# Finer slicing of the per-tile term reduction on the vector engine, and a new schedule for the cross-1 matmuls and c1 split

A Trainium2 kernel in raw Bass, reviewed for correctness before it was run.

## The reference

~~~python
import numpy as np
import jax
import jax.numpy as jnp
def _softmax(x, axis=-1):
    return jax.nn.softmax(x, axis=axis)
def _gelu(x):
    return jax.nn.gelu(x, approximate=True)
def _silu(x):
    return jax.nn.silu(x)
def _sigmoid(x):
    return jax.nn.sigmoid(x)
def _layernorm(x, axis=-1, eps=1e-05):
    m = jnp.mean(x, axis=axis, keepdims=True)
    v = jnp.var(x, axis=axis, keepdims=True)
    return (x - m) / jnp.sqrt(v + eps)
def _scatter_add(tgt, idx, src, axis=0):
    return tgt.at[idx].add(src)
def _segment_sum(src, seg, n):
    return jax.ops.segment_sum(src, seg, n)
kernel_name = 'mk_dlrm_tower_d1_rec_r8_e83bab'
def setup_inputs(seed: int=0):
    np.random.seed(seed)
    _w = jnp.asarray
    def _rec_inputs():
        import jax
        import jax.numpy as jnp
        _tk = jax.random.key(seed)
        dense_ctx = jax.random.normal(jax.random.fold_in(_tk, 190), (512, 16), jnp.float32)
        ids = jnp.stack([jax.random.randint(jax.random.fold_in(_tk, 200 + f), (512,), 0, v, jnp.int32) for f, v in enumerate([1250, 125000, 1000, 1000, 1000, 125000, 1250, 12500, 125000, 1250, 1250, 1000, 1000, 1000, 1000, 12500, 1250, 125000, 12500, 12500, 12500, 12500, 1000, 125000, 125000, 12500, 12500, 1000, 1250, 1250, 12500, 1250, 1000, 1250, 1000, 125000, 1000, 125000, 1000])], axis=1)
        tbl_0 = 0.05 * jax.random.normal(jax.random.fold_in(_tk, 500 + 0), (1250, 16), jnp.float32)
        tbl_1 = 0.05 * jax.random.normal(jax.random.fold_in(_tk, 500 + 1), (125000, 16), jnp.float32)
        tbl_2 = 0.05 * jax.random.normal(jax.random.fold_in(_tk, 500 + 2), (1000, 16), jnp.float32)
        tbl_3 = 0.05 * jax.random.normal(jax.random.fold_in(_tk, 500 + 3), (1000, 16), jnp.float32)
        tbl_4 = 0.05 * jax.random.normal(jax.random.fold_in(_tk, 500 + 4), (1000, 16), jnp.float32)
        tbl_5 = 0.05 * jax.random.normal(jax.random.fold_in(_tk, 500 + 5), (125000, 16), jnp.float32)
        tbl_6 = 0.05 * jax.random.normal(jax.random.fold_in(_tk, 500 + 6), (1250, 16), jnp.float32)
        tbl_7 = 0.05 * jax.random.normal(jax.random.fold_in(_tk, 500 + 7), (12500, 16), jnp.float32)
        tbl_8 = 0.05 * jax.random.normal(jax.random.fold_in(_tk, 500 + 8), (125000, 16), jnp.float32)
        tbl_9 = 0.05 * jax.random.normal(jax.random.fold_in(_tk, 500 + 9), (1250, 16), jnp.float32)
        tbl_10 = 0.05 * jax.random.normal(jax.random.fold_in(_tk, 500 + 10), (1250, 16), jnp.float32)
        tbl_11 = 0.05 * jax.random.normal(jax.random.fold_in(_tk, 500 + 11), (1000, 16), jnp.float32)
        tbl_12 = 0.05 * jax.random.normal(jax.random.fold_in(_tk, 500 + 12), (1000, 16), jnp.float32)
        tbl_13 = 0.05 * jax.random.normal(jax.random.fold_in(_tk, 500 + 13), (1000, 16), jnp.float32)
        tbl_14 = 0.05 * jax.random.normal(jax.random.fold_in(_tk, 500 + 14), (1000, 16), jnp.float32)
        tbl_15 = 0.05 * jax.random.normal(jax.random.fold_in(_tk, 500 + 15), (12500, 16), jnp.float32)
        tbl_16 = 0.05 * jax.random.normal(jax.random.fold_in(_tk, 500 + 16), (1250, 16), jnp.float32)
        tbl_17 = 0.05 * jax.random.normal(jax.random.fold_in(_tk, 500 + 17), (125000, 16), jnp.float32)
        tbl_18 = 0.05 * jax.random.normal(jax.random.fold_in(_tk, 500 + 18), (12500, 16), jnp.float32)
        tbl_19 = 0.05 * jax.random.normal(jax.random.fold_in(_tk, 500 + 19), (12500, 16), jnp.float32)
        tbl_20 = 0.05 * jax.random.normal(jax.random.fold_in(_tk, 500 + 20), (12500, 16), jnp.float32)
        tbl_21 = 0.05 * jax.random.normal(jax.random.fold_in(_tk, 500 + 21), (12500, 16), jnp.float32)
        tbl_22 = 0.05 * jax.random.normal(jax.random.fold_in(_tk, 500 + 22), (1000, 16), jnp.float32)
        tbl_23 = 0.05 * jax.random.normal(jax.random.fold_in(_tk, 500 + 23), (125000, 16), jnp.float32)
        tbl_24 = 0.05 * jax.random.normal(jax.random.fold_in(_tk, 500 + 24), (125000, 16), jnp.float32)
        tbl_25 = 0.05 * jax.random.normal(jax.random.fold_in(_tk, 500 + 25), (12500, 16), jnp.float32)
        tbl_26 = 0.05 * jax.random.normal(jax.random.fold_in(_tk, 500 + 26), (12500, 16), jnp.float32)
        tbl_27 = 0.05 * jax.random.normal(jax.random.fold_in(_tk, 500 + 27), (1000, 16), jnp.float32)
        tbl_28 = 0.05 * jax.random.normal(jax.random.fold_in(_tk, 500 + 28), (1250, 16), jnp.float32)
        tbl_29 = 0.05 * jax.random.normal(jax.random.fold_in(_tk, 500 + 29), (1250, 16), jnp.float32)
        tbl_30 = 0.05 * jax.random.normal(jax.random.fold_in(_tk, 500 + 30), (12500, 16), jnp.float32)
        tbl_31 = 0.05 * jax.random.normal(jax.random.fold_in(_tk, 500 + 31), (1250, 16), jnp.float32)
        tbl_32 = 0.05 * jax.random.normal(jax.random.fold_in(_tk, 500 + 32), (1000, 16), jnp.float32)
        tbl_33 = 0.05 * jax.random.normal(jax.random.fold_in(_tk, 500 + 33), (1250, 16), jnp.float32)
        tbl_34 = 0.05 * jax.random.normal(jax.random.fold_in(_tk, 500 + 34), (1000, 16), jnp.float32)
        tbl_35 = 0.05 * jax.random.normal(jax.random.fold_in(_tk, 500 + 35), (125000, 16), jnp.float32)
        tbl_36 = 0.05 * jax.random.normal(jax.random.fold_in(_tk, 500 + 36), (1000, 16), jnp.float32)
        tbl_37 = 0.05 * jax.random.normal(jax.random.fold_in(_tk, 500 + 37), (125000, 16), jnp.float32)
        tbl_38 = 0.05 * jax.random.normal(jax.random.fold_in(_tk, 500 + 38), (1000, 16), jnp.float32)
        _rk = jax.random.fold_in(_tk, 7)
        W_top1 = 0.05 * jax.random.normal(jax.random.fold_in(_tk, 801), (400, 512), jnp.float32)
        W_top2 = 0.0441942 * jax.random.normal(jax.random.fold_in(_tk, 802), (512, 256), jnp.float32)
        W_top3 = 0.0625 * jax.random.normal(jax.random.fold_in(_tk, 803), (256, 1), jnp.float32)
        b_top1 = jnp.zeros((512,), jnp.float32)
        b_top2 = jnp.zeros((256,), jnp.float32)
        return (dense_ctx, ids, tbl_0, tbl_1, tbl_2, tbl_3, tbl_4, tbl_5, tbl_6, tbl_7, tbl_8, tbl_9, tbl_10, tbl_11, tbl_12, tbl_13, tbl_14, tbl_15, tbl_16, tbl_17, tbl_18, tbl_19, tbl_20, tbl_21, tbl_22, tbl_23, tbl_24, tbl_25, tbl_26, tbl_27, tbl_28, tbl_29, tbl_30, tbl_31, tbl_32, tbl_33, tbl_34, tbl_35, tbl_36, tbl_37, tbl_38, W_top1, b_top1, W_top2, b_top2, W_top3)
    dense_ctx, ids, tbl_0, tbl_1, tbl_2, tbl_3, tbl_4, tbl_5, tbl_6, tbl_7, tbl_8, tbl_9, tbl_10, tbl_11, tbl_12, tbl_13, tbl_14, tbl_15, tbl_16, tbl_17, tbl_18, tbl_19, tbl_20, tbl_21, tbl_22, tbl_23, tbl_24, tbl_25, tbl_26, tbl_27, tbl_28, tbl_29, tbl_30, tbl_31, tbl_32, tbl_33, tbl_34, tbl_35, tbl_36, tbl_37, tbl_38, W_top1, b_top1, W_top2, b_top2, W_top3 = _rec_inputs()
    def _L0_rec_setup():
        import jax, jax.numpy as jnp
        import numpy as np
        B, F0, D = (256, 39, 16)
        CROSS = [128, 128, 128]
        key = jax.random.key(seed)
        k0, k1, k2, k3 = jax.random.split(key, 4)
        inputs = jax.random.normal(k0, (B, F0, D), dtype=jnp.float32)
        f0 = jax.random.normal(k1, (F0 * F0, CROSS[0]), dtype=jnp.float32) * 0.05
        f1 = jax.random.normal(k2, (CROSS[0] * F0, CROSS[1]), dtype=jnp.float32) * 0.05
        f2 = jax.random.normal(k3, (CROSS[1] * F0, CROSS[2]), dtype=jnp.float32) * 0.05
        return {'inputs': inputs, 'f0': f0, 'f1': f1, 'f2': f2}
    _L0_rec_all = _L0_rec_setup()
    _L0_rec_in = {k: v for k, v in _L0_rec_all.items() if k in ('f0', 'f1', 'f2')}
    del _L0_rec_all
    return {'dense_ctx': dense_ctx, 'ids': ids, 'tbl_0': tbl_0, 'tbl_1': tbl_1, 'tbl_2': tbl_2, 'tbl_3': tbl_3, 'tbl_4': tbl_4, 'tbl_5': tbl_5, 'tbl_6': tbl_6, 'tbl_7': tbl_7, 'tbl_8': tbl_8, 'tbl_9': tbl_9, 'tbl_10': tbl_10, 'tbl_11': tbl_11, 'tbl_12': tbl_12, 'tbl_13': tbl_13, 'tbl_14': tbl_14, 'tbl_15': tbl_15, 'tbl_16': tbl_16, 'tbl_17': tbl_17, 'tbl_18': tbl_18, 'tbl_19': tbl_19, 'tbl_20': tbl_20, 'tbl_21': tbl_21, 'tbl_22': tbl_22, 'tbl_23': tbl_23, 'tbl_24': tbl_24, 'tbl_25': tbl_25, 'tbl_26': tbl_26, 'tbl_27': tbl_27, 'tbl_28': tbl_28, 'tbl_29': tbl_29, 'tbl_30': tbl_30, 'tbl_31': tbl_31, 'tbl_32': tbl_32, 'tbl_33': tbl_33, 'tbl_34': tbl_34, 'tbl_35': tbl_35, 'tbl_36': tbl_36, 'tbl_37': tbl_37, 'tbl_38': tbl_38, 'W_top1': W_top1, 'b_top1': b_top1, 'W_top2': W_top2, 'b_top2': b_top2, 'W_top3': W_top3, 'L0_rec_f0': _L0_rec_in['f0'], 'L0_rec_f1': _L0_rec_in['f1'], 'L0_rec_f2': _L0_rec_in['f2']}
def reference(dense_ctx, ids, tbl_0, tbl_1, tbl_2, tbl_3, tbl_4, tbl_5, tbl_6, tbl_7, tbl_8, tbl_9, tbl_10, tbl_11, tbl_12, tbl_13, tbl_14, tbl_15, tbl_16, tbl_17, tbl_18, tbl_19, tbl_20, tbl_21, tbl_22, tbl_23, tbl_24, tbl_25, tbl_26, tbl_27, tbl_28, tbl_29, tbl_30, tbl_31, tbl_32, tbl_33, tbl_34, tbl_35, tbl_36, tbl_37, tbl_38, W_top1, b_top1, W_top2, b_top2, W_top3, L0_rec_f0, L0_rec_f1, L0_rec_f2):
    import jax
    import jax.numpy as jnp
    def _L0_rec_ref(inputs, f0, f1, f2):
        import jax, jax.numpy as jnp
        import numpy as np
        B, F0, D = (256, 39, 16)
        CROSS = [128, 128, 128]
        filters = [f0, f1, f2]
        x0 = inputs
        xk = inputs
        outs = []
        for W in filters:
            b, f, d = x0.shape
            g = xk.shape[1]
            z = jnp.einsum('bfd,bgd->bfgd', x0, xk).reshape(b, f * g, d)
            cur = jnp.einsum('bpd,pm->bmd', z, W)
            outs.append(cur)
            xk = cur
        result = jnp.concatenate(outs, axis=1)
        return jnp.sum(result, axis=-1)
    e = jnp.stack([tbl_0[ids[:, 0]], tbl_1[ids[:, 1]], tbl_2[ids[:, 2]], tbl_3[ids[:, 3]], tbl_4[ids[:, 4]], tbl_5[ids[:, 5]], tbl_6[ids[:, 6]], tbl_7[ids[:, 7]], tbl_8[ids[:, 8]], tbl_9[ids[:, 9]], tbl_10[ids[:, 10]], tbl_11[ids[:, 11]], tbl_12[ids[:, 12]], tbl_13[ids[:, 13]], tbl_14[ids[:, 14]], tbl_15[ids[:, 15]], tbl_16[ids[:, 16]], tbl_17[ids[:, 17]], tbl_18[ids[:, 18]], tbl_19[ids[:, 19]], tbl_20[ids[:, 20]], tbl_21[ids[:, 21]], tbl_22[ids[:, 22]], tbl_23[ids[:, 23]], tbl_24[ids[:, 24]], tbl_25[ids[:, 25]], tbl_26[ids[:, 26]], tbl_27[ids[:, 27]], tbl_28[ids[:, 28]], tbl_29[ids[:, 29]], tbl_30[ids[:, 30]], tbl_31[ids[:, 31]], tbl_32[ids[:, 32]], tbl_33[ids[:, 33]], tbl_34[ids[:, 34]], tbl_35[ids[:, 35]], tbl_36[ids[:, 36]], tbl_37[ids[:, 37]], tbl_38[ids[:, 38]]], axis=1)
    z = _L0_rec_ref(e, L0_rec_f0, L0_rec_f1, L0_rec_f2)
    z = z.reshape(z.shape[0], -1)
    h = jnp.concatenate([z, dense_ctx], axis=1)
    h = jnp.maximum(h @ W_top1 + b_top1, 0.0)
    h = jnp.maximum(h @ W_top2 + b_top2, 0.0)
    y = h @ W_top3
    return y
_drawn_inputs = setup_inputs
def setup_inputs(seed=0):
    import zlib
    import numpy as np
    out = dict(_drawn_inputs(seed))
    spreads = {'b_top1': (0.0, 0.605), 'b_top2': (0.0, 0.28)}
    factors = {'tbl_0': 4.428,
     'tbl_1': 4.865,
     'tbl_2': 4.733,
     'tbl_3': 5.015,
     'tbl_4': 4.989,
     'tbl_5': 5.146,
     'tbl_6': 4.784,
     'tbl_7': 4.786,
     'tbl_8': 4.974,
     'tbl_9': 4.626,
     'tbl_10': 4.823,
     'tbl_11': 4.825,
     'tbl_12': 4.523,
     'tbl_13': 4.582,
     'tbl_14': 4.878,
     'tbl_15': 5.108,
     'tbl_16': 5.24,
     'tbl_17': 4.919,
     'tbl_18': 5.054,
     'tbl_19': 5.012,
     'tbl_20': 4.972,
     'tbl_21': 4.787,
     'tbl_22': 4.655,
     'tbl_23': 4.843,
     'tbl_24': 4.781,
     'tbl_25': 4.454,
     'tbl_26': 4.966,
     'tbl_27': 5.365,
     'tbl_28': 4.726,
     'tbl_29': 4.628,
     'tbl_30': 4.945,
     'tbl_31': 4.504,
     'tbl_32': 5.038,
     'tbl_33': 4.982,
     'tbl_34': 4.643,
     'tbl_35': 4.893,
     'tbl_36': 4.787,
     'tbl_37': 5.076,
     'tbl_38': 5.125,
     'L0_rec_f1': 4.87,
     'L0_rec_f2': 8.0}
    for name, (base, spread) in spreads.items():
        noise = np.random.default_rng([zlib.crc32(name.encode()), seed]).standard_normal(out[name].shape)
        drawn = base * np.exp(spread * noise) if base else spread * noise
        out[name] = jnp.asarray(drawn.astype(out[name].dtype))
    for name, factor in factors.items():
        out[name] = (out[name] * factor).astype(out[name].dtype)
    return out
~~~

## The kernel before

This version passed the check below.

~~~python
from contextlib import ExitStack
import numpy as np
import concourse.bass as bass
from concourse import mybir
from concourse.alu_op_type import AluOpType as ALU
F32 = mybir.dt.float32
F32R = mybir.dt.float32r
I32 = mybir.dt.int32
ACT = mybir.ActivationFunctionType
AX_X = mybir.AxisListType.X
FIELDS = 39
EMB = 16
BATCH = 512
MAPS = 128
P = 128
SAMPLES = P // EMB
TILES = 4
CHUNKS = 4
GROUPS = BATCH // P
GROUP_TILES = TILES * CHUNKS
CHUNK = TILES * P
CHUNK_SAMPLES = TILES * SAMPLES
SHIFTS = (FIELDS + 1) // 2
SHIFT0 = FIELDS - SHIFTS + 1
PAIRS = SHIFTS * FIELDS
CROSS = PAIRS - FIELDS
BLOCK_SHIFTS = P // FIELDS
BLOCK = BLOCK_SHIFTS * FIELDS
PAIR_BLOCKS = -(-SHIFTS // BLOCK_SHIFTS)
def block_shifts(k):
    return range(BLOCK_SHIFTS * k, min(BLOCK_SHIFTS * (k + 1), SHIFTS))
def block_rows(k):
    return len(block_shifts(k)) * FIELDS
BANK_FIELDS = 4
BANKS = -(-FIELDS // BANK_FIELDS)
RING = 5
ACT_BANKS = (0, 2, 3, 5, 6, 8, 9)
DVE_BANKS = (1, 4, 7)
assert sorted(ACT_BANKS + DVE_BANKS) == list(range(BANKS))
def bank_fields(j):
    return range(BANK_FIELDS * j, min(BANK_FIELDS * (j + 1), FIELDS))
ACT_SLOT = {f: n for n, f in enumerate(f for j in ACT_BANKS for f in bank_fields(j))}
DVE_ORDER = [f for j in DVE_BANKS for f in bank_fields(j)]
SLOTS = len(ACT_SLOT) + 2
POS_CROSS1 = (0, 5, 10, 15, 20, 25, 30)
POS_CROSS1_LATE = (8, 12, 16, 20, 23, 27, 30)
POS_C1_HIGH = 32
POS_C1_LOW = 33
POS_TILE_T = 5
POS_ROWS = 28
POS_FIELD_T = (29, 32, 35, 38)
POS_POOLED = 2
POS_CROSS3 = (176, 177, 178, 179, 180, 181)
POS_OUT2 = 180
POS_OUT3 = 182
POS_TOWER1 = (184, 185, 186, 187)
POS_RELU1 = 188
POS_TOWER2 = 190
POS_RELU2 = 191
POS_TOWER3 = 194
POS_Y = 195
FIRST = 4
GATHER_STEPS = 7
MLP1 = 512
MLP2 = 256
DENSE = 16
K_MLP1 = 3
def at(group, per_group, const):
    return group * per_group + const
def cin_program(nc, ids, tables, dense_t, w0_a, w0_b, w1, w2, wt1, bt1, wt2, bt2, wt3, out):
    with ExitStack() as ctx:
        def sb(name, shape, dt=F32):
            return ctx.enter_context(nc.sbuf_tensor(name, shape, dt))
        def sem(name):
            return ctx.enter_context(nc.semaphore(name))
        prod = ctx.enter_context(nc.psum_tensor("prod", [P, RING, 512], F32))
        aux = ctx.enter_context(nc.psum_tensor("aux", [P, 512], F32))
        mid = ctx.enter_context(nc.psum_tensor("mid", [P, 512], F32))
        pool_ps = ctx.enter_context(nc.psum_tensor("pool_ps", [P, 512], F32))
        ids_sb = sb("ids_sb", [P, FIELDS], I32)
        rows = sb("rows", [P, 2 * FIELDS, EMB])
        x_field = sb("x_field", [2 * FIELDS, P * EMB])
        x_col = sb("x_col", [P, CHUNKS, TILES, FIELDS])
        pair_one = sb("pair_one", [BLOCK, 2, CHUNK])
        pairs = sb("pairs", [BLOCK, 2, PAIR_BLOCKS, CHUNK])
        w0_sum = sb("w0_sum", [BLOCK, PAIR_BLOCKS, MAPS])
        w1_h = sb("w1_h", [P, FIELDS * MAPS], F32R)
        w1_l = sb("w1_l", [P, FIELDS * MAPS], F32R)
        w2_sb = sb("w2_sb", [P, FIELDS * MAPS])
        c1_h = sb("c1_h", [P, 2, CHUNK], F32R)
        c1_l = sb("c1_l", [P, 2, CHUNK], F32R)
        terms = sb("terms", [P, 2, SLOTS, MAPS])
        c2 = sb("c2", [P, 2, MAPS])
        x_diag = sb("x_diag", [P, TILES, SAMPLES, FIELDS + 1])
        pooled = sb("pooled", [P, FIELDS + 1, P])
        out1 = sb("out1", [P, P])
        out1_done = sb("out1_done", [P, P])
        out2 = sb("out2", [P, P])
        out3 = sb("out3", [P, P])
        dense_sb = sb("dense_sb", [DENSE, BATCH])
        wt1_sb = sb("wt1_sb", [P, K_MLP1, MLP1])
        wt1_d = sb("wt1_d", [DENSE, MLP1])
        wt2_sb = sb("wt2_sb", [P, MLP1 // P, MLP2])
        wt3_sb = sb("wt3_sb", [P, MLP2 // P])
        bt1_sb = sb("bt1_sb", [P, MLP1 // P])
        bt2_sb = sb("bt2_sb", [P, MLP2 // P])
        h1 = sb("h1", [P, MLP1 // P, P])
        h2 = sb("h2", [P, MLP2 // P, P])
        y_sb = sb("y_sb", [1, BATCH])
        ident = sb("ident", [P, P])
        own = sb("own", [P, SAMPLES])
        warm = sb("warm", [P, 1])
        w1_raw = pooled[:, :, :].rearrange("p f b -> p (f b)")[:, 0:FIELDS * MAPS]
        w0_a_raw = terms[:, 0, 0:PAIR_BLOCKS, :]
        w0_b_raw = terms[:, 0, PAIR_BLOCKS:2 * PAIR_BLOCKS, :]
        ids_loaded = sem("ids_loaded")
        w0_loaded = sem("w0_loaded")
        w1_loaded = sem("w1_loaded")
        w2_loaded = sem("w2_loaded")
        tower_loaded = sem("tower_loaded")
        rows_loaded = sem("rows_loaded")
        rows_doubled = sem("rows_doubled")
        consts_step = sem("consts_step")
        consts_ready = sem("consts_ready")
        w0_zeroed = sem("w0_zeroed")
        w0_ready = sem("w0_ready")
        w1_high = sem("w1_high")
        w1_ready = sem("w1_ready")
        field_t_ready = sem("field_t_ready")
        field_t_copied = sem("field_t_copied")
        tile_t_ready = sem("tile_t_ready")
        x_col_ready = sem("x_col_ready")
        one_loaded = [sem(f"one_loaded_{n}") for n in range(2)]
        other_loaded = [[sem(f"other_loaded_{n}_{k}") for k in range(PAIR_BLOCKS)] for n in range(2)]
        first_pairs_ready = sem("first_pairs_ready")
        pairs_ready = sem("pairs_ready")
        cross1_ready = sem("cross1_ready")
        c1_high = sem("c1_high")
        c1_low = sem("c1_low")
        out1_saved = sem("out1_saved")
        out1_ready = sem("out1_ready")
        prod_ready = sem("prod_ready")
        act_bank_done = sem("act_bank_done")
        dve_unit_done = sem("dve_unit_done")
        c2_ready = sem("c2_ready")
        x_diag_ready = sem("x_diag_ready")
        pool_ready = sem("pool_ready")
        pooled_saved = sem("pooled_saved")
        cross3_ready = sem("cross3_ready")
        out2_ready = sem("out2_ready")
        out3_ready = sem("out3_ready")
        h1_ready = sem("h1_ready")
        h1_saved = sem("h1_saved")
        h2_ready = sem("h2_ready")
        h2_saved = sem("h2_saved")
        y_ready = sem("y_ready")
        y_saved = sem("y_saved")
        y_stored = sem("y_stored")
        def act_count(group, t, n):
            return at(group, len(ACT_BANKS) * GROUP_TILES, len(ACT_BANKS) * t + n)
        def dve_count(group, t, n):
            return at(group, len(DVE_ORDER) * GROUP_TILES, len(DVE_ORDER) * t + n)
        def tile_count(group, t, per_tile=1):
            return at(group, per_tile * GROUP_TILES, per_tile * t)
        def chunk_count(group, c, per_chunk=1):
            return at(group, per_chunk * CHUNKS, per_chunk * c)
        def parity_count(group, c, per_chunk):
            return at(group, per_chunk * CHUNKS // 2, per_chunk * (c // 2 + 1))
        def is_first(group, c):
            return isinstance(group, int) and group == 0 and c == 0
        def wait_pairs(eng, group, c, k):
            if is_first(group, c):
                eng.wait_ge(first_pairs_ready, k + 1)
            else:
                eng.wait_ge(pairs_ready, chunk_count(group, c, PAIR_BLOCKS) + (k + 1 - PAIR_BLOCKS))
        def make_pairs(ns, c, k, done):
            n = block_rows(k)
            ns.tensor_tensor(pairs[0:n, c % 2, k, :], pairs[0:n, c % 2, k, :], pair_one[0:n, c % 2, :],
                             ALU.mult).then_inc(done, 1)
        def comes_late(group, c):
            return c % CHUNKS == 0 or isinstance(group, int) and group == 0 and c == 1
        def pool_products(group, c, i):
            todo = [(c + 1, k) for k in ((1,), (2, 3), (4, 5, 6), ())[i]]
            if i == 0 and comes_late(group, c + 1):
                todo = [(c + 1, 0)] + todo
            if i == TILES - 1 and not comes_late(group, c + 2):
                todo = todo + [(c + 2, 0)]
            return [(chunk, k) for chunk, k in todo if not (is_last(group) and chunk >= CHUNKS)]
        def run(step, eng, before):
            before()
            for t in range(FIRST):
                step(0, t)
            with eng.Fori(0, GROUPS - 1) as group:
                for t in range(FIRST, FIRST + GROUP_TILES):
                    step(group, t)
            for t in range(FIRST, GROUP_TILES):
                step(GROUPS - 1, t)
        def is_last(group):
            return isinstance(group, int) and group == GROUPS - 1
        def is_start(group, t):
            return isinstance(group, int) and group == 0 and t == 0
        block = ctx.enter_context(nc.Block())
        @block.sync
        def _(sp):
            sp.dma_start(ids_sb[:, :], ids[0:P, :]).then_inc(ids_loaded, 16)
            full, rest = (PAIR_BLOCKS - 1) * BLOCK, block_rows(PAIR_BLOCKS - 1)
            sp.dma_start(w0_a_raw[0:BLOCK, 0:PAIR_BLOCKS - 1, :],
                         w0_a[0:full, :].rearrange("(k p) m -> p k m", p=BLOCK)).then_inc(w0_loaded, 16)
            sp.dma_start(w0_a_raw[0:rest, PAIR_BLOCKS - 1, :], w0_a[full:PAIRS, :]).then_inc(w0_loaded, 16)
            sp.dma_start(w0_b_raw[0:BLOCK, 0:PAIR_BLOCKS - 1, :],
                         w0_b[0:full, :].rearrange("(k p) m -> p k m", p=BLOCK)).then_inc(w0_loaded, 16)
            sp.wait_ge(w0_zeroed, 1)
            sp.dma_start(w0_b_raw[0:CROSS - full, PAIR_BLOCKS - 1, :], w0_b[full:CROSS, :]).then_inc(w0_loaded, 16)
            sp.dma_start(w1_raw.rearrange("g (f m) -> g f m", m=MAPS),
                         w1.rearrange("(f g) m -> g f m", g=MAPS)).then_inc(w1_loaded, 16)
            sp.dma_start(w2_sb[:, :].rearrange("g (f m) -> g f m", m=MAPS),
                         w2.rearrange("(f g) m -> g f m", g=MAPS)).then_inc(w2_loaded, 16)
            sp.dma_start(wt1_sb[:, :, :], wt1[0:K_MLP1 * P, :].rearrange("(k p) m -> p k m", p=P)).then_inc(tower_loaded, 16)
            sp.dma_start(wt1_d[:, :], wt1[K_MLP1 * P:, :]).then_inc(tower_loaded, 16)
            sp.dma_start(wt2_sb[:, :, :], wt2.rearrange("(k p) m -> p k m", p=P)).then_inc(tower_loaded, 16)
            sp.dma_start(wt3_sb[:, :], wt3).then_inc(tower_loaded, 16)
            sp.dma_start(bt1_sb[:, :], bt1).then_inc(tower_loaded, 16)
            sp.dma_start(bt2_sb[:, :], bt2).then_inc(tower_loaded, 16)
            sp.dma_start(dense_sb[:, :], dense_t).then_inc(tower_loaded, 16)
            def spread_fields(group, c):
                cols = slice((c % CHUNKS) * CHUNK, (c % CHUNKS + 1) * CHUNK)
                if c % CHUNKS == 0:
                    sp.wait_ge(field_t_copied, at(group, len(POS_FIELD_T), (c // CHUNKS + 1) * len(POS_FIELD_T)))
                elif not (isinstance(group, int) and group == 0 and c < 2):
                    sp.wait_ge(cross1_ready, chunk_count(group, c - 1))
                for r in range(BLOCK_SHIFTS):
                    sp.dma_start(pair_one[r * FIELDS:(r + 1) * FIELDS, c % 2, :],
                                 x_field[0:FIELDS, cols]).then_inc(one_loaded[c % 2], 16)
                for k in range(PAIR_BLOCKS):
                    for r, t in enumerate(block_shifts(k)):
                        sp.dma_start(pairs[r * FIELDS:(r + 1) * FIELDS, c % 2, k, :],
                                     x_field[SHIFT0 + t:SHIFT0 + t + FIELDS, cols]).then_inc(other_loaded[c % 2][k], 16)
            spread_fields(0, 0)
            spread_fields(0, 1)
            with sp.Fori(0, GROUPS - 1) as group:
                sp.wait_ge(rows_loaded, at(group, 16 * FIELDS, 16 * FIELDS))
                sp.dma_start(ids_sb[:, :], ids[bass.ds(group * P + P, P), :]).then_inc(ids_loaded, 16)
                for c in range(2, 2 + CHUNKS):
                    spread_fields(group, c)
            for c in range(2, CHUNKS):
                spread_fields(GROUPS - 1, c)
            sp.wait_ge(y_saved, GROUPS)
            sp.dma_start(out, y_sb[:, :]).then_inc(y_stored, 16)
            sp.wait_ge(y_stored, 16)
        @block.gpsimd
        def _(pool):
            def gather(fields):
                for f in fields:
                    nc.gpsimd.indirect_dma_start(
                        rows[:, f, :], None, tables[f],
                        bass.IndirectOffsetOnAxis(ap=ids_sb[:, f:f + 1], axis=0)).then_inc(rows_loaded, 16)
            def products(group, c, k):
                if k == 0:
                    pool.wait_ge(one_loaded[c % 2], parity_count(group, c, 16 * BLOCK_SHIFTS))
                pool.wait_ge(other_loaded[c % 2][k], parity_count(group, c, 16 * len(block_shifts(k))))
                make_pairs(nc.gpsimd, c, k, pairs_ready)
            def before():
                nc.gpsimd.memset(ident[:, :], 0.0).then_inc(consts_step, 1)
                nc.gpsimd.memset(own[:, :], 1.0).then_inc(consts_step, 1)
                pool.wait_ge(consts_step, 2)
                nc.gpsimd.affine_select(out=ident[:, :], in_=ident[:, :], compare_op=ALU.not_equal, fill=1.0,
                                        base=0, pattern=[[-1, P]], channel_multiplier=1)
                nc.gpsimd.affine_select(out=own[:, :], in_=own[:, :], compare_op=ALU.is_ge, fill=0.0,
                                        base=0, pattern=[[-EMB, SAMPLES]], channel_multiplier=1).then_inc(consts_step, 1)
                pool.wait_ge(consts_step, 3)
                nc.gpsimd.affine_select(out=own[:, :], in_=own[:, :], compare_op=ALU.is_ge, fill=0.0,
                                        base=EMB - 1, pattern=[[EMB, SAMPLES]], channel_multiplier=-1).then_inc(consts_step, 1)
                pool.wait_ge(consts_step, 4)
                nc.gpsimd.tensor_copy(x_diag[:, :, :, FIELDS],
                                      own[:, :].unsqueeze(1).broadcast_to([P, TILES, SAMPLES])).then_inc(consts_ready, 1)
                pool.wait_ge(ids_loaded, 16)
                gather(range(FIELDS))
            per_step = -(-FIELDS // GATHER_STEPS)
            def step(group, t):
                c, i = t // TILES, t % TILES
                gathers = FIRST <= t < FIRST + GATHER_STEPS and not is_last(group)
                if gathers and t == FIRST:
                    pool.wait_ge(ids_loaded, at(group, 16, 32))
                    pool.wait_ge(field_t_ready, at(group, len(POS_FIELD_T), len(POS_FIELD_T)))
                pool.wait_ge(x_col_ready, chunk_count(group, c + 1))
                if not (isinstance(group, int) and group == 0 and t < TILES):
                    pool.wait_ge(pool_ready, tile_count(group, t - TILES + 1))
                nc.gpsimd.tensor_tensor(
                    x_diag[:, i, :, 0:FIELDS],
                    x_col[:, c % CHUNKS, i, 0:FIELDS].unsqueeze(1).broadcast_to([P, SAMPLES, FIELDS]),
                    own[:, :].unsqueeze(2).broadcast_to([P, SAMPLES, FIELDS]), ALU.mult).then_inc(x_diag_ready, 1)
                for chunk, k in pool_products(group, c, i):
                    products(group, chunk, k)
                if gathers:
                    gather(range(FIELDS)[(t - FIRST) * per_step:(t - FIRST + 1) * per_step])
            run(step, pool, before)
        @block.tensor
        def _(pe):
            def field_transposes(group, g, bank):
                pe.wait_ge(consts_ready, 1)
                if g == 0:
                    pe.wait_ge(rows_doubled, at(group, 1, 1))
                    if not (isinstance(group, int) and group == 0):
                        pe.wait_ge(x_col_ready, chunk_count(group, 0))
                elif bank is aux:
                    pe.wait_ge(field_t_copied, at(group, len(POS_FIELD_T), g))
                for d in range(4):
                    mm = pe.matmul(bank[0:2 * FIELDS, d * P:(d + 1) * P], rows[:, :, 4 * g + d], ident[:, :],
                                   start=True, stop=True)
                mm.then_inc(field_t_ready, 1)
            def tile_transposes(group, c):
                pe.wait_ge(consts_ready, 1)
                if c % CHUNKS == 0:
                    pe.wait_ge(field_t_copied, at(group, len(POS_FIELD_T), (c // CHUNKS + 1) * len(POS_FIELD_T)))
                if not is_first(group, c):
                    pe.wait_ge(x_col_ready, chunk_count(group, c))
                for i in range(TILES):
                    cols = (c % CHUNKS * TILES + i) * P
                    mm = pe.matmul(aux[:, i * FIELDS:(i + 1) * FIELDS], x_field[0:FIELDS, cols:cols + P],
                                   ident[0:FIELDS, 0:FIELDS], start=True, stop=True)
                mm.then_inc(tile_t_ready, 1)
            def cross1(group, c, k):
                if k == 0:
                    if is_first(group, c):
                        pe.wait_ge(w0_ready, 1)
                    else:
                        pe.wait_ge(out1_saved, chunk_count(group, c))
                wait_pairs(pe, group, c, k)
                n = block_rows(k)
                mm = pe.matmul(mid[:, :], w0_sum[0:n, k, :], pairs[0:n, c % 2, k, :],
                               start=(k == 0), stop=(k == PAIR_BLOCKS - 1))
                if k == PAIR_BLOCKS - 1:
                    mm.then_inc(cross1_ready, 1)
            def pool_columns(group, t):
                pe.wait_ge(c2_ready, tile_count(group, t + 1, 2))
                pe.wait_ge(x_diag_ready, tile_count(group, t + 1))
                if not is_start(group, t):
                    pe.wait_ge(pooled_saved, tile_count(group, t))
                n = SAMPLES * (FIELDS + 1)
                pe.matmul(pool_ps[:, 0:n], c2[:, t % 2, :],
                          x_diag[:, t % TILES, :, :].rearrange("p b f -> p (b f)"),
                          start=True, stop=True).then_inc(pool_ready, 1)
            def cross3(group, fields):
                if fields[0] == 0:
                    pe.wait_ge(pooled_saved, tile_count(group, GROUP_TILES))
                    pe.wait_ge(w2_loaded, 16)
                for f in fields:
                    mm = pe.matmul(aux[:, 0:P], w2_sb[:, f * MAPS:(f + 1) * MAPS], pooled[:, f, :],
                                   start=(f == 0), stop=(f == FIELDS - 1))
                if fields[-1] == FIELDS - 1:
                    mm.then_inc(cross3_ready, 1)
            def tower1(group, j):
                if j == 0:
                    pe.wait_ge(out3_ready, at(group, 1, 1))
                    pe.wait_ge(out1_ready, at(group, 1, 1))
                    pe.wait_ge(out2_ready, at(group, 1, 1))
                    pe.wait_ge(tower_loaded, 16 * 7)
                cols = slice(j * P, (j + 1) * P)
                for k, z in enumerate((out1_done[:, :], out2[:, :], out3[:, :])):
                    pe.matmul(aux[:, cols], wt1_sb[:, k, cols], z, start=(k == 0), stop=False)
                mm = pe.matmul(aux[:, cols], wt1_d[:, cols], dense_sb[:, bass.ds(group * P, P)],
                               start=False, stop=True)
                if j == MLP1 // P - 1:
                    mm.then_inc(h1_ready, 1)
            def tower2(group):
                pe.wait_ge(h1_saved, at(group, 1, 1))
                for j in range(MLP2 // P):
                    cols = slice(j * P, (j + 1) * P)
                    for k in range(MLP1 // P):
                        mm = pe.matmul(aux[:, cols], wt2_sb[:, k, cols], h1[:, k, :],
                                       start=(k == 0), stop=(k == MLP1 // P - 1))
                mm.then_inc(h2_ready, 1)
            def tower3(group):
                pe.wait_ge(h2_saved, at(group, 1, 1))
                for k in range(MLP2 // P):
                    mm = pe.matmul(aux[0:1, 0:P], wt3_sb[:, k:k + 1], h2[:, k, :],
                                   start=(k == 0), stop=(k == MLP2 // P - 1))
                mm.then_inc(y_ready, 1)
            def before():
                for g in range(4):
                    field_transposes(0, g, prod[:, g, :])
                tile_transposes(0, 0)
                for k in range(PAIR_BLOCKS):
                    cross1(0, 0, k)
            cross3_step = -(-FIELDS // len(POS_CROSS3))
            def step(group, t):
                c, i = t // TILES, t % TILES
                for j in range(BANKS):
                    n = BANKS * t + j
                    if i == 0 and j == 0:
                        pe.wait_ge(c1_low, chunk_count(group, c + 1))
                        if is_start(group, t):
                            pe.wait_ge(w1_ready, 1)
                    if not (isinstance(group, int) and group == 0 and n < RING):
                        tb, jb = (n - RING) // BANKS, (n - RING) % BANKS
                        if jb in ACT_BANKS:
                            pe.wait_ge(act_bank_done, act_count(group, tb, ACT_BANKS.index(jb) + 1))
                        else:
                            pe.wait_ge(dve_unit_done, dve_count(group, tb, BANK_FIELDS * (DVE_BANKS.index(jb) + 1)))
                    fs = bank_fields(j)
                    cols = slice(fs[0] * MAPS, (fs[-1] + 1) * MAPS)
                    bank = prod[:, n % RING, 0:len(fs) * MAPS]
                    high = c1_h[:, c % 2, i * P:(i + 1) * P]
                    low = c1_l[:, c % 2, i * P:(i + 1) * P]
                    pe.matmul(bank, high, w1_h[:, cols], start=True, stop=False)
                    pe.matmul(bank, high, w1_l[:, cols], start=False, stop=False)
                    pe.matmul(bank, low, w1_h[:, cols], start=False, stop=True).then_inc(prod_ready, 1)
                    pos = BANKS * i + j
                    next_chunk = not (is_last(group) and c + 1 >= CHUNKS)
                    if next_chunk:
                        positions = POS_CROSS1_LATE if comes_late(group, c + 1) else POS_CROSS1
                        if pos in positions:
                            cross1(group, c + 1, positions.index(pos))
                        if pos == POS_TILE_T:
                            tile_transposes(group, c + 1)
                    if c % CHUNKS == 2 and pos in POS_FIELD_T and not is_last(group):
                        field_transposes(group + 1, POS_FIELD_T.index(pos), aux)
                    if j == POS_POOLED and not (isinstance(group, int) and group == 0 and t < 2):
                        pool_columns(group, t - 2)
                    if n in POS_CROSS3:
                        first = POS_CROSS3.index(n) * cross3_step
                        cross3(group, range(FIELDS)[first:first + cross3_step])
                    if n in POS_TOWER1:
                        tower1(group, POS_TOWER1.index(n))
                    if n == POS_TOWER2:
                        tower2(group)
                    if n == POS_TOWER3:
                        tower3(group)
            run(step, pe, before)
            last = GROUPS - 1
            pool_columns(last, GROUP_TILES - 2)
            pool_columns(last, GROUP_TILES - 1)
            cross3(last, range(FIELDS))
            for j in range(MLP1 // P):
                tower1(last, j)
            tower2(last)
            tower3(last)
        @block.scalar
        def _(act):
            def copy_fields(group, g, bank):
                if g == 0 and not (isinstance(group, int) and group == 0):
                    act.wait_ge(pairs_ready, chunk_count(group, 0, PAIR_BLOCKS) - PAIR_BLOCKS)
                act.wait_ge(field_t_ready, at(group, 4, g + 1))
                nc.scalar.activation(
                    x_field[:, :].rearrange("f (b d) -> f d b", d=EMB)[:, 4 * g:4 * g + 4, :],
                    bank[0:2 * FIELDS, :].rearrange("f (d b) -> f d b", b=P), ACT.Copy).then_inc(field_t_copied, 1)
            def copy_columns(group, c):
                act.wait_ge(tile_t_ready, chunk_count(group, c + 1))
                nc.scalar.activation(x_col[:, c % CHUNKS, :, :],
                                     aux[:, 0:TILES * FIELDS].rearrange("p (i f) -> p i f", f=FIELDS),
                                     ACT.Copy).then_inc(x_col_ready, 1)
            def c1_highs(group, c):
                act.wait_ge(cross1_ready, chunk_count(group, c + 1))
                nc.scalar.activation(c1_h[:, c % 2, :], mid[:, :], ACT.Copy).then_inc(c1_high, 1)
            def save_pooled(group, t):
                act.wait_ge(pool_ready, tile_count(group, t + 1))
                if t == GROUP_TILES:
                    act.wait_ge(out2_ready, at(group, 1, 1))
                b = SAMPLES * (t % GROUP_TILES)
                nc.scalar.activation(
                    pooled[:, :, b:b + SAMPLES],
                    pool_ps[:, 0:SAMPLES * (FIELDS + 1)].rearrange("g (b f) -> g f b", b=SAMPLES),
                    ACT.Copy).then_inc(pooled_saved, 1)
            def save_out2(group):
                act.wait_ge(pooled_saved, tile_count(group, GROUP_TILES))
                nc.scalar.activation(out2[:, :], pooled[:, FIELDS, :], ACT.Copy).then_inc(out2_ready, 1)
            def before():
                act.wait_ge(consts_ready, 1)
                nc.scalar.activation(warm[:, :], ident[:, 0:1], ACT.Copy)
                for g in range(4):
                    copy_fields(0, g, prod[:, g, :])
                copy_columns(0, 0)
                c1_highs(0, 0)
                act.wait_ge(w0_ready, 1)
            def step(group, t):
                c, i = t // TILES, t % TILES
                for j in range(BANKS):
                    if j in ACT_BANKS:
                        if i == 0 and j == 0:
                            act.wait_ge(x_col_ready, chunk_count(group, c + 1))
                        if j == 0 and not (isinstance(group, int) and group == 0 and t < 2):
                            act.wait_ge(c2_ready, tile_count(group, t - 1, 2))
                        act.wait_ge(prod_ready, tile_count(group, t, BANKS) + (j + 1))
                        for f in bank_fields(j):
                            b = f % BANK_FIELDS
                            a = nc.scalar.activation(
                                terms[:, t % 2, ACT_SLOT[f], :],
                                prod[:, (BANKS * t + j) % RING, b * MAPS:(b + 1) * MAPS], ACT.Copy,
                                scale=x_col[:, c % CHUNKS, i, f:f + 1])
                        a.then_inc(act_bank_done, 1)
                    pos = BANKS * i + j
                    if not (is_last(group) and c + 1 >= CHUNKS):
                        if pos == POS_C1_HIGH:
                            c1_highs(group, c + 1)
                        if pos - 2 == POS_TILE_T:
                            copy_columns(group, c + 1)
                    if c % CHUNKS == 2 and pos - 1 in POS_FIELD_T and not is_last(group):
                        copy_fields(group + 1, POS_FIELD_T.index(pos - 1), aux)
                    if j == POS_POOLED + 2 and not (isinstance(group, int) and group == 0 and t < 2):
                        save_pooled(group, t - 2)
                    if BANKS * t + j == POS_OUT2:
                        save_out2(group)
            run(step, act, before)
            save_pooled(GROUPS - 1, GROUP_TILES - 2)
            save_pooled(GROUPS - 1, GROUP_TILES - 1)
            save_out2(GROUPS - 1)
        @block.vector
        def _(dve):
            def double_rows(group):
                dve.wait_ge(rows_loaded, at(group, 16 * FIELDS, 16 * FIELDS))
                nc.vector.tensor_copy(rows[:, FIELDS:2 * FIELDS, :],
                                      rows[:, 0:FIELDS, :]).then_inc(rows_doubled, 1)
            def c1_lows(group, c):
                dve.wait_ge(c1_high, chunk_count(group, c + 1))
                nc.vector.tensor_tensor(c1_l[:, c % 2, :], mid[:, :], c1_h[:, c % 2, :].bitcast(F32),
                                        ALU.subtract).then_inc(c1_low, 1)
                q = c % CHUNKS
                if q == 0 and c > 0:
                    keep_out1(group)
                    dve.wait_ge(out1_ready, at(group, 1, 1))
                nc.vector.tensor_reduce(out1[:, q * CHUNK_SAMPLES:(q + 1) * CHUNK_SAMPLES],
                                        mid[:, :].rearrange("m (b d) -> m b d", d=EMB), AX_X,
                                        ALU.add).then_inc(out1_saved, 1)
            def keep_out1(group):
                dve.wait_ge(out1_saved, chunk_count(group, CHUNKS))
                nc.vector.tensor_copy(out1_done[:, :], out1[:, :]).then_inc(out1_ready, 1)
            def sum_terms(group, t, half):
                dve.wait_ge(act_bank_done, act_count(group, t + 1, 0))
                dve.wait_ge(dve_unit_done, dve_count(group, t + 1, 0))
                if not (isinstance(group, int) and group == 0 and t < 2):
                    dve.wait_ge(pool_ready, tile_count(group, t - 1))
                cols = slice(half * MAPS // 2, (half + 1) * MAPS // 2)
                nc.vector.tensor_reduce(c2[:, t % 2, cols],
                                        terms[:, t % 2, :, cols].rearrange("p s m -> p m s"), AX_X,
                                        ALU.add).then_inc(c2_ready, 1)
            def save_out3(group):
                dve.wait_ge(cross3_ready, at(group, 1, 1))
                nc.vector.tensor_copy(out3[:, :], aux[:, 0:P]).then_inc(out3_ready, 1)
            def relu(ready, saved, dst, bias, n, group):
                dve.wait_ge(ready, at(group, 1, 1))
                for j in range(n):
                    v = nc.vector.tensor_scalar(dst[:, j, :], aux[:, j * P:(j + 1) * P], bias[:, j:j + 1], 0.0,
                                                ALU.add, ALU.max)
                v.then_inc(saved, 1)
            def save_y(group):
                dve.wait_ge(y_ready, at(group, 1, 1))
                nc.vector.tensor_scalar(y_sb[:, bass.ds(group * P, P)], aux[0:1, 0:P], 1.0, None,
                                        ALU.mult).then_inc(y_saved, 1)
            def before():
                nc.vector.memset(w0_b_raw[:, PAIR_BLOCKS - 1, :], 0.0).then_inc(w0_zeroed, 1)
                full = PAIR_BLOCKS - 1
                dve.wait_ge(w0_zeroed, 1)
                dve.wait_ge(w0_loaded, 16 * 4)
                parts = ((slice(0, BLOCK), slice(0, full)),
                         (slice(0, block_rows(full)), slice(full, PAIR_BLOCKS)))
                for r, k in parts:
                    v = nc.vector.tensor_tensor(w0_sum[r, k, :], w0_a_raw[r, k, :], w0_b_raw[r, k, :], ALU.add)
                v.then_inc(w0_ready, 1)
                dve.wait_ge(w1_loaded, 16)
                nc.vector.tensor_copy(w1_h[:, :], w1_raw).then_inc(w1_high, 1)
                dve.wait_ge(w1_high, 1)
                nc.vector.tensor_tensor(w1_l[:, :], w1_raw, w1_h[:, :].bitcast(F32),
                                        ALU.subtract).then_inc(w1_ready, 1)
                double_rows(0)
                dve.wait_ge(one_loaded[0], 16 * BLOCK_SHIFTS)
                for k in range(PAIR_BLOCKS):
                    dve.wait_ge(other_loaded[0][k], 16 * len(block_shifts(k)))
                    make_pairs(nc.vector, 0, k, first_pairs_ready)
                c1_lows(0, 0)
            def step(group, t):
                c, i = t // TILES, t % TILES
                for j in range(BANKS):
                    if j in DVE_BANKS:
                        if j == DVE_BANKS[0]:
                            dve.wait_ge(x_col_ready, chunk_count(group, c + 1))
                        dve.wait_ge(prod_ready, tile_count(group, t, BANKS) + (j + 1))
                        for f in bank_fields(j):
                            b, n = f % BANK_FIELDS, DVE_ORDER.index(f)
                            src = prod[:, (BANKS * t + j) % RING, b * MAPS:(b + 1) * MAPS]
                            x = x_col[:, c % CHUNKS, i, f:f + 1]
                            acc = terms[:, t % 2, SLOTS - 2 + n % 2, :]
                            if n < 2:
                                v = nc.vector.tensor_scalar(acc, src, x, None, ALU.mult)
                            else:
                                dve.wait_ge(dve_unit_done, dve_count(group, t, n - 1))
                                v = nc.vector.scalar_tensor_tensor(out=acc, in0=src, scalar=x, in1=acc,
                                                                   op0=ALU.mult, op1=ALU.add)
                            v.then_inc(dve_unit_done, 1)
                    if j == 1 and not is_start(group, t):
                        sum_terms(group, t - 1, 0)
                    if j == 5 and not is_start(group, t):
                        sum_terms(group, t - 1, 1)
                    pos = BANKS * i + j
                    if not (is_last(group) and c + 1 >= CHUNKS):
                        if pos == POS_C1_LOW:
                            c1_lows(group, c + 1)
                    if c % CHUNKS == 2 and pos == POS_ROWS and not is_last(group):
                        double_rows(group + 1)
                    n = BANKS * t + j
                    if n == POS_OUT3:
                        save_out3(group)
                    if n == POS_RELU1:
                        relu(h1_ready, h1_saved, h1, bt1_sb, MLP1 // P, group)
                    if n == POS_RELU2:
                        relu(h2_ready, h2_saved, h2, bt2_sb, MLP2 // P, group)
                    if n == POS_Y:
                        save_y(group)
            run(step, dve, before)
            last = GROUPS - 1
            sum_terms(last, GROUP_TILES - 1, 0)
            sum_terms(last, GROUP_TILES - 1, 1)
            keep_out1(last)
            save_out3(last)
            relu(h1_ready, h1_saved, h1, bt1_sb, MLP1 // P, last)
            relu(h2_ready, h2_saved, h2, bt2_sb, MLP2 // P, last)
            save_y(last)
def kernel(**inputs):
    import concourse.bacc as bacc
    from concourse.bass_utils import run_bass_kernel_spmd
    f = np.tile(np.arange(FIELDS), SHIFTS)
    g = (f + SHIFT0 + np.repeat(np.arange(SHIFTS), FIELDS)) % FIELDS
    w0 = np.asarray(inputs["L0_rec_f0"])
    arrays = {
        "ids": np.asarray(inputs["ids"]),
        "dense_t": np.asarray(inputs["dense_ctx"]).T,
        "w0_a": w0[f * FIELDS + g],
        "w0_b": w0[(g * FIELDS + f)[:CROSS]],
        "w1": inputs["L0_rec_f1"],
        "w2": inputs["L0_rec_f2"],
        "wt1": inputs["W_top1"],
        "bt1": np.asarray(inputs["b_top1"]).reshape(MLP1 // P, P).T,
        "wt2": inputs["W_top2"],
        "bt2": np.asarray(inputs["b_top2"]).reshape(MLP2 // P, P).T,
        "wt3": np.asarray(inputs["W_top3"]).reshape(MLP2 // P, P).T,
    }
    for n in range(FIELDS):
        arrays[f"tbl_{n}"] = inputs[f"tbl_{n}"]
    arrays = {n: np.ascontiguousarray(a) for n, a in arrays.items()}
    nc = bacc.Bacc("TRN2", target_bir_lowering=False, num_devices=1)
    ap = {n: nc.dram_tensor(n, a.shape, mybir.dt.from_np(a.dtype), kind="ExternalInput").ap()
          for n, a in arrays.items()}
    out = nc.dram_tensor("y", (1, BATCH), F32, kind="ExternalOutput").ap()
    cin_program(nc, ap["ids"], [ap[f"tbl_{n}"] for n in range(FIELDS)], ap["dense_t"], ap["w0_a"], ap["w0_b"],
                ap["w1"], ap["w2"], ap["wt1"], ap["bt1"], ap["wt2"], ap["bt2"], ap["wt3"], out)
    result = run_bass_kernel_spmd(nc, [arrays], core_ids=[0])
    return result.results[0]["y"].reshape(BATCH, 1)
~~~

## The change

The per-tile sum of `terms` into `c2` on the vector engine is cut from two 64-column halves into four 32-column parts, issued after banks 1, 3, 5 and 8. A long reduce then no longer sits in front of the vector engine's share of the product banks. The cross-1 matmuls for the next chunk, and the high and low halves of `c1`, move a few bank positions later to spread the load. The `c2_ready` counts are rescaled through `SUM_PARTS` so that the consumers still wait for a whole tile.

~~~diff
--- before.py
+++ after.py
@@ -41,15 +41,17 @@
     return range(BANK_FIELDS * j, min(BANK_FIELDS * (j + 1), FIELDS))
 ACT_SLOT = {f: n for n, f in enumerate(f for j in ACT_BANKS for f in bank_fields(j))}
 DVE_ORDER = [f for j in DVE_BANKS for f in bank_fields(j)]
 SLOTS = len(ACT_SLOT) + 2
-POS_CROSS1 = (0, 5, 10, 15, 20, 25, 30)
-POS_CROSS1_LATE = (8, 12, 16, 20, 23, 27, 30)
-POS_C1_HIGH = 32
-POS_C1_LOW = 33
+POS_CROSS1 = (0, 6, 11, 16, 21, 26, 31)
+POS_CROSS1_LATE = (8, 12, 16, 20, 24, 28, 31)
+POS_C1_HIGH = 33
+POS_C1_LOW = 35
 POS_TILE_T = 5
 POS_ROWS = 28
 POS_FIELD_T = (29, 32, 35, 38)
+SUM_BANKS = (1, 3, 5, 8)
+SUM_PARTS = len(SUM_BANKS)
 POS_POOLED = 2
 POS_CROSS3 = (176, 177, 178, 179, 180, 181)
 POS_OUT2 = 180
 POS_OUT3 = 182
@@ -331,9 +333,9 @@
                                start=(k == 0), stop=(k == PAIR_BLOCKS - 1))
                 if k == PAIR_BLOCKS - 1:
                     mm.then_inc(cross1_ready, 1)
             def pool_columns(group, t):
-                pe.wait_ge(c2_ready, tile_count(group, t + 1, 2))
+                pe.wait_ge(c2_ready, tile_count(group, t + 1, SUM_PARTS))
                 pe.wait_ge(x_diag_ready, tile_count(group, t + 1))
                 if not is_start(group, t):
                     pe.wait_ge(pooled_saved, tile_count(group, t))
                 n = SAMPLES * (FIELDS + 1)
@@ -478,9 +480,9 @@
                     if j in ACT_BANKS:
                         if i == 0 and j == 0:
                             act.wait_ge(x_col_ready, chunk_count(group, c + 1))
                         if j == 0 and not (isinstance(group, int) and group == 0 and t < 2):
-                            act.wait_ge(c2_ready, tile_count(group, t - 1, 2))
+                            act.wait_ge(c2_ready, tile_count(group, t - 1, SUM_PARTS))
                         act.wait_ge(prod_ready, tile_count(group, t, BANKS) + (j + 1))
                         for f in bank_fields(j):
                             b = f % BANK_FIELDS
                             a = nc.scalar.activation(
@@ -523,14 +525,14 @@
                                         ALU.add).then_inc(out1_saved, 1)
             def keep_out1(group):
                 dve.wait_ge(out1_saved, chunk_count(group, CHUNKS))
                 nc.vector.tensor_copy(out1_done[:, :], out1[:, :]).then_inc(out1_ready, 1)
-            def sum_terms(group, t, half):
+            def sum_terms(group, t, part):
                 dve.wait_ge(act_bank_done, act_count(group, t + 1, 0))
                 dve.wait_ge(dve_unit_done, dve_count(group, t + 1, 0))
                 if not (isinstance(group, int) and group == 0 and t < 2):
                     dve.wait_ge(pool_ready, tile_count(group, t - 1))
-                cols = slice(half * MAPS // 2, (half + 1) * MAPS // 2)
+                cols = slice(part * MAPS // SUM_PARTS, (part + 1) * MAPS // SUM_PARTS)
                 nc.vector.tensor_reduce(c2[:, t % 2, cols],
                                         terms[:, t % 2, :, cols].rearrange("p s m -> p m s"), AX_X,
                                         ALU.add).then_inc(c2_ready, 1)
             def save_out3(group):
@@ -585,12 +587,10 @@
                                 dve.wait_ge(dve_unit_done, dve_count(group, t, n - 1))
                                 v = nc.vector.scalar_tensor_tensor(out=acc, in0=src, scalar=x, in1=acc,
                                                                    op0=ALU.mult, op1=ALU.add)
                             v.then_inc(dve_unit_done, 1)
-                    if j == 1 and not is_start(group, t):
-                        sum_terms(group, t - 1, 0)
-                    if j == 5 and not is_start(group, t):
-                        sum_terms(group, t - 1, 1)
+                    if j in SUM_BANKS and not is_start(group, t):
+                        sum_terms(group, t - 1, SUM_BANKS.index(j))
                     pos = BANKS * i + j
                     if not (is_last(group) and c + 1 >= CHUNKS):
                         if pos == POS_C1_LOW:
                             c1_lows(group, c + 1)
@@ -606,10 +606,10 @@
                     if n == POS_Y:
                         save_y(group)
             run(step, dve, before)
             last = GROUPS - 1
-            sum_terms(last, GROUP_TILES - 1, 0)
-            sum_terms(last, GROUP_TILES - 1, 1)
+            for part in range(SUM_PARTS):
+                sum_terms(last, GROUP_TILES - 1, part)
             keep_out1(last)
             save_out3(last)
             relu(h1_ready, h1_saved, h1, bt1_sb, MLP1 // P, last)
             relu(h2_ready, h2_saved, h2, bt2_sb, MLP2 // P, last)
~~~

## The check

The check is the build for the chip, then a run in the instruction-level simulator with its race detector on. The run must end, and the outputs must be finite and agree with the reference within bounds. The ways it can end:

A. it passes
B. a data race: two accesses to the same memory (SBUF, PSUM or DRAM) that nothing orders, a PSUM bank conflict among them
C. a semaphore race: a wait that different increments can meet, or an increment or clear that is not ordered with a wait and can change what the wait sees
D. deadlock or hang: instructions wait on each other for ever, whether the build finds the cycle, the simulator stops, or the run times out
E. NaN or inf turns up in an output or on the way
F. wrong values: finite, but they differ from the reference by more than the check allows
G. a read of memory that was never written or still holds another tile's data, or an access out of bounds
H. the build refuses the kernel: no space, an operand or instruction that the hardware rules do not allow, or a check of the builder such as low-precision accumulation
I. the chip stops the program with an error

## The review, before the run

**`terms` accumulator slots on the vector engine (least trust).** The vector engine owns slots 27 and 28 of `terms[:, t % 2]`.
- In tile t it sums tile t-1, so it reads parity (t-1)%2. In tile t+1, bank 1, units n=0 and n=1 overwrite slots 27 and 28 of that same parity with `tensor_scalar(acc, src, x, None, ALU.mult)`.
- The `if n < 2` branch has no wait on the vector engine's own work. It is preceded only by `x_col_ready` and `prod_ready`.

Before the change, the last read was at j=5 and bank 7 followed it.
- Unit n=10 there waits `dve_count(group, t, 9)`, which is unit 8, issued after that reduce.
- Completion of unit 8 therefore ordered the reduce before the next tile's overwrite.

Now part 3 is issued at j=8, after the last vector bank (7). Its only increment is on `c2_ready`, to 4t. The possible paths from there to the overwrite in tile t+1 are:
- ACT waits for 4t at j=0 of tile t+1. Its bank 0 result is first needed by PE at bank 5.
- PE waits for 4t in `pool_columns` at j=2, after bank 2's matmul.
- The vector engine's wait is for `prod_ready` = 10(t+1)+2, PE bank 1. That matmul waited only for ACT bank 6 of tile t.

None of these orders the reduce before the write. Only near the group end, where PE waits `h1_saved` at n=190, is one tile covered by accident. The first exposed pair is `sum_terms(0, 0, 3)` in tile 1, which reads `terms[:, 0, :, 96:128]`, against units 0 and 1 of tile 2.

Only program order on one engine is left. The old code does not rely on that for a write after a read:
- `c1_lows` waits `out1_ready` between the copy out of `out1` and its overwrite, both on the vector engine.
- `save_pooled` waits `out2_ready` at `t == GROUP_TILES`, both on ACT.

Neither wait serves another purpose. The detector probably wants a semaphore here as well; if it accepts queue order, the kernel passes.

**`c2` and `c2_ready`.** There are four increments per tile, 256 in all, from one engine.
- `pool_columns(t)` waits 4(t+1). ACT at tile t waits 4(t-1). Both mean every part.
- Column slices are 32·part to 32·part+32, disjoint and covering 128.
- Reuse of a `c2` parity is held by `pool_ready >= t-1` in each part. Safe.

**Other reads in `sum_terms`.** Each part waits `act_bank_done` and `dve_unit_done` for the whole tile. Units at banks 4 and 7 write the other parity. Part 2 at j=5 is still covered by unit 10's wait. Safe.

**Cross-1 schedule.**
- Both lists have seven increasing entries, so every block runs once; start is k=0 and stop is k=6.
- Blocks move later or stay, and each still waits for its pairs in `wait_pairs`.
- k=0 still waits `out1_saved`, so `mid` is read before it is overwritten.

**`c1` split.**
- PE signals `cross1_ready` at position 31, ACT copies at 33, the vector engine subtracts at 35, and PE needs `c1_low` at the next chunk's position 0.
- Parity reuse of `c1_h` and `c1_l` is covered by PE order behind `cross1_ready`.

**Deadlock.**
- ACT at tile t+1 needs part 3 from tile t, which needs PE bank 7 and ACT's tile t-1.
- Field transposes at 32, 35 and 38 wait on ACT copies at 30, 33 and 36. ACT's position 33 needs PE position 31 only. No cycle.

**PSUM.** `mid` goes ACT, then vector, through `c1_high`. `aux` keeps its old positions. The `prod` ring waits are untouched.

**Shapes, numerics, tail.** The reduce order within a column is unchanged. The tail issues four parts, so the last count is 4·64. No new uninitialised read.

Chances: A 24, B 70, C 1, D 2, E 0, F 1, G 1, H 1, I 0.

Forecast: B.

## The result

The version failed with a data race.

~~~text
RaceCondition: Single-core race (core 0)
WRITE(terms) without proper synchronization with prior op READ(terms) which is DVE instruction #43, but this WRITE is only synchronized with DVE instructions through #40.
Prior Instruction I-4741 : DVE TensorReduce wait:S[dve_unit_done]>=12 out=[dt.float32@c2_set+96:[[256, 128], [1, 32]]] in=[dt.float32@terms_set+96:[[7424, 128], [1, 32], [128, 29]]] op=AluOpType.add axis=AxisListType.X  update:S[c2_ready]++1
Current Instruction I-4744 : DVE TensorScalarPtr wait:S[prod_ready]>=22 out=[dt.float32@terms_set+3456:[[7424, 128], [1, 128]]] in=[dt.float32@prod_set+512:[[2560, 128], [1, 128]], dt.float32@x_col_set+82:[[624, 128], [1, 1]]] op0=AluOpType.mult reverse0=False op1=AluOpType.bypass reverse1=False apply_transpose=False is_tensor_scalar_addr=False is_scalar_tensor_tensor=False is_tensor_tensor_scan=False negate_second_output=False  update:S[dve_unit_done]++1
~~~

## The repair

A later version passed the same check. Against the failing version:

~~~diff
--- before.py
+++ after.py
@@ -575,6 +575,8 @@
                     if j in DVE_BANKS:
                         if j == DVE_BANKS[0]:
                             dve.wait_ge(x_col_ready, chunk_count(group, c + 1))
+                            if not (isinstance(group, int) and group == 0 and t < 2):
+                                dve.wait_ge(c2_ready, tile_count(group, t - 1, SUM_PARTS))
                         dve.wait_ge(prod_ready, tile_count(group, t, BANKS) + (j + 1))
                         for f in bank_fields(j):
                             b, n = f % BANK_FIELDS, DVE_ORDER.index(f)
~~~

## Why

**The two accesses.** The reading instruction writes `c2_set+96` and waits `dve_unit_done` >= 12. Column 96 is the start of part 3 in parity 0, and 12 is `dve_count(0, 1, 0)`. It is therefore `sum_terms(0, 0, 3)`, issued in tile 1 at j=8.

The writing instruction waits `prod_ready` >= 22, which is `tile_count(0, 2, BANKS) + 2`, so it is in tile 2, bank 1. `terms_set+3456` is 27·128, slot 27 of parity 0, which is unit n=0. `x_col_set+82` is 2·39+4, field 4, the first field of bank 1. The write overwrites a slot that the reduce sums.

**The numbers #43 and #40.** The vector instructions, counted from one, are:
- `before()`: one memset, two w0 adds, two w1 splits, one row copy, seven pair products and two from `c1_lows`, which makes 15.
- Tile 0: twelve units, 16 to 27.
- Tile 1: units 28–31, part 0 is 32, part 1 is 33, units 34–37, part 2 is 38, units 39–42, part 3 is 43.

Unit n=11 (#42) waits `dve.wait_ge(dve_unit_done, dve_count(group, t, n - 1))`, that is 22, the value that unit n=9 (#40) raises. No later wait before the write tells the vector engine anything further about its own work; part 3 itself waits only for 12. The wait for 22 covers parts 0 to 2 and stops short of part 3.

**Why nothing else helps.** Part 3 increments only `c2_ready`, to 4. In tile 2, ACT waits for that 4 before bank 0, and PE waits for it in `pool_columns` after the bank 2 matmul. The write waits for the bank 1 matmul, whose ring wait is for ACT bank 6 of tile 1. No chain of waits leads from the reduce to the write, and the detector did not accept program order on one engine in its place.

**What the change did.** The last reduce used to sit at j=5, before bank 7, and the self-waits of units 10 and 11 reached past it. `SUM_BANKS = (1, 3, 5, 8)` puts the last one behind bank 7, the last vector bank of the tile.

**The repair.** Before bank 1 it adds `dve.wait_ge(c2_ready, tile_count(group, t - 1, SUM_PARTS))`. At tile 2 this is 4. Only `sum_terms` on the vector engine increments `c2_ready`, in order, so 4 means that part 3 of tile 0 has completed. At tile t the count covers every part up to tile t-2, the last tile with the same parity.

Units n=0 and n=1 both come after the wait, so both accumulator slots are covered. The guard `t < 2` in group 0 skips the tiles in which no earlier use of the slots exists. The awaited reduce was issued earlier in the same queue, so the wait cannot deadlock on it.

This is a cure: it orders completion of the read before the overwrite. The later version passed.

**Lines not involved.** The new `POS_CROSS1`, `POS_CROSS1_LATE`, `POS_C1_HIGH` and `POS_C1_LOW`, the rescaled counts in `pool_columns` and on ACT, and the four-part tail play no part in this race. The repair leaves them as they are.

**Not settled.** Moving the last part back in front of bank 7 should also bring it under the self-waits; not run. No output values from the failing version are shown.

## On a chip

Not settled by anything shown. The Trainium skill's page "VectorE: DVE Perf Modes" says that the drain after each op is no data-visibility fence and measures stale reads for a read directly after a write on this engine, but it gives no measurement for one instruction's write after an earlier instruction's read. A harmful overlap would need the multiply to store columns 96 to 127 of the slot before the reduce ahead of it in the queue has fetched them.

## The review in hindsight

The review forecast B and named the pair that the tool reported: "`sum_terms(0, 0, 3)` in tile 1" against "units 0 and 1 of tile 2". The deciding step was to ask which wait had covered the last reduce before the change, find the self-wait of the bank 7 units, and see that j=8 lies behind them. It then followed `c2_ready` through ACT and PE and showed that neither path reaches the bank 1 matmul. It read the existing waits on `out1_ready` and `out2_ready` as signs that the detector wants a semaphore for an overwrite after a read on one engine.

One statement in that trace is too strong: "Only near the group end, where PE waits `h1_saved` at n=190, is one tile covered by accident." A second accidental cover exists. `double_rows(group + 1)` is issued at position 28, just after part 3 at j=8. PE waits `rows_doubled` at position 29, before the next tile's bank 1 matmul. That orders one more tile in each chunk with `c % CHUNKS == 2`, except in the last group. It does not touch tile 2, so the forecast stands.

In the deadlock notes, "ACT's position 33 needs PE position 31 only" is too narrow: bank 3 there waits for PE position 33, and the field copy, where there is one, for position 32. Both come before the PE position 35 that waits on that copy, so there is still no cycle.

## What to carry to other kernels

When an instruction moves later in a loop body, find which wait used to cover it and check that the wait still comes after it; a self-wait meant for something else may have been doing the work. For each buffer reused by parity, name the semaphore that carries the last read to the next overwrite, even when one engine does both, because here the detector did not take the vector engine's queue order as a substitute. When a reduction is split into parts, trace the last part separately: here three of the four were still covered.
